# A change to a kernel

A Trainium2 kernel in raw Bass. Each change is traced through the code before it is run; then its result is given, and at the end why.

## The inputs

From the reference program:

~~~python
kernel_name = 'mk_xattn_ffn_d1_seqx_r4_cf50e4'
~~~

The reference program's inputs, by name, type and shape:

~~~text
x: float32 [2, 1024, 256]
ctx_1024: float32 [2, 77, 256]
mask_1xSxS2_ff0: float32 [1, 1024, 77]
L0_xattn_kernel_q: float32 [256, 256]
L0_xattn_bias_q: float32 [256]
L0_xattn_kernel_k: float32 [256, 256]
L0_xattn_bias_k: float32 [256]
L0_xattn_kernel_v: float32 [256, 256]
L0_xattn_bias_v: float32 [256]
L0_ffn_gate_w: float32 [256, 32]
L0_ffn_shared_gate_w: float32 [256, 512]
L0_ffn_shared_up_w: float32 [256, 512]
L0_ffn_shared_down_w: float32 [512, 256]
L0_ffn_routed_gate_w: float32 [32, 256, 512]
L0_ffn_routed_up_w: float32 [32, 256, 512]
L0_ffn_routed_down_w: float32 [32, 512, 256]
~~~

## The kernel

This version passes the check below. Parts that the changes do not touch are left out, as marked.

~~~python
from contextlib import ExitStack
import concourse.bass as bass
from concourse import mybir
ALU = mybir.AluOpType
ACT = mybir.ActivationFunctionType
AX = mybir.AxisListType
F32 = mybir.dt.float32
BF16 = mybir.dt.bfloat16
I32 = mybir.dt.int32
U32 = mybir.dt.uint32
P = 128
def build_cross_attention_moe(nc, x, ctx_in, mask, wq, bq, wk, bk, wv, bv, gate_w,
                              sh_gate_w, sh_up_w, sh_down_w, ex_gate_w, ex_up_w, ex_down_w, out):
    B, S, D = x.shape
    KV = ctx_in.shape[1]
    NE = gate_w.shape[1]
    FF = sh_gate_w.shape[1]
    T = B * S
    NT = T // P
    NTB = S // P
    NU = NT // 2
    KD = D // P
    KF = FF // P
    GT = 512
    QUADS = 4
    LW = P // QUADS
    MAX_CHUNKS = NE + (T - NE) // LW
    STORE = 16
    SLOTS = (MAX_CHUNKS + STORE - 1) // STORE * STORE
    DQ = D // QUADS
    RING = 8
    SORTED_RING = 4
    EPS = 1e-5
    SCALE = float(D) ** -0.5
    LOG_LW = LW.bit_length() - 1
    assert D == 256 and KD == 2 and GT == 4 * P and NE % RING == 0 and FF == 512
    assert SLOTS < P
    x_t = x.rearrange("b s d -> (b s) d").rearrange("(i p) d -> p i d", p=P)
    out_t = out.rearrange("b s d -> (b s) d").rearrange("(i p) d -> p i d", p=P)
    sorted_rows = nc.dram_tensor("sorted_rows", [T, D], F32, kind="Internal").ap()
    sorted_t = sorted_rows.rearrange("(i p) d -> p i d", p=P)
    slot_rows = nc.dram_tensor("slot_rows", [SLOTS * LW, D], F32, kind="Internal").ap()
    slot_c = slot_rows.rearrange("(c t) (a d) -> c a t d", t=LW, a=QUADS)
    with ExitStack() as st:
        def sb(name, shape, dt=F32):
            return st.enter_context(nc.sbuf_tensor(name, shape, dt))
        def sem(name):
            return st.enter_context(nc.semaphore(name))
        bank = [st.enter_context(nc.psum_tensor(f"bank{i}", [P, 512], F32)) for i in range(8)]
        ident = sb("ident", [P, P])
        before = sb("before", [P, P], BF16)
# ... lines 52 to 59 left out
        taken = [0]
        def carve(parts, *shape):
            n = 1
            for s_ in shape:
                n *= s_
            a = taken[0]
            taken[0] += n
            assert taken[0] <= 2 * KF * GT
            view = h_place[0:parts, a:a + n]
            if len(shape) == 2:
                view = view.rearrange("p (a b) -> p a b", a=shape[0])
            return view
# ... lines 72 to 78 left out
        kT = carve(P, KD, B * KV)
        bq_wide = carve(P, KD, P)
        mask_sb = carve(P, NTB, KV)
        bq_row = sb("bq_row", [1, D])
        bk_row = sb("bk_row", [1, D])
        bv_row = sb("bv_row", [1, D])
        v_sb = sb("v_sb", [KV, B, D])
        qk = sb("qk", [P, KD, B * KV])
        bias_k = sb("bias_k", [P, B * KV])
        late = sb("late", [P, 3 * KD * GT + 2 * 4 * D + B * NTB * KV])
        y_all = late[:, 0:SLOTS * DQ].rearrange("p (c d) -> p c d", c=SLOTS)
        xnT_first = late[:, 0:3 * KD * GT].rearrange("p (g k t) -> p g k t", g=3, k=KD)
        at = 3 * KD * GT
        pairT = late[:, at:at + 4 * D].rearrange("p (a b c d) -> p a b c d", a=2, b=2, c=KD)
        sorted_own = late[:, at + 4 * D:at + 8 * D].rearrange("p (a d) -> p a d", a=4)
        mask_flat = late[:, at + 8 * D:at + 8 * D + B * NTB * KV]
        mask_b = mask_flat.rearrange("p (b i k) -> p b i k", b=B, i=NTB)
        assert SLOTS * DQ <= at + 8 * D + B * NTB * KV
        x1 = sb("x1", [P, NT, D])
        xs_flat = sb("xs_flat", [P, KD * (T + LW)])
        xn = xs_flat[:, 0:NT * D].rearrange("p (i d) -> p i d", i=NT)
        xsT = xs_flat[:].rearrange("p (k t) -> p k t", k=KD)
        tot_first = late[:, at:at + 4 * D].rearrange("p (w e i) -> p w e i", w=2, e=NE)
        tot, first = tot_first[:, 0], tot_first[:, 1]
        probs = sb("probs", [P, 6, KV])
        pT = sb("pT", [KV, 2, 2, P])
        stats1 = sb("stats1", [P, NT, 6])
        stats2 = sb("stats2", [P, NT, 6])
        mv1 = sb("mv1", [P, NT, 2])
        mv2 = sb("mv2", [P, NT, 2])
        var1 = sb("var1", [P, NT])
        var2 = sb("var2", [P, NT])
# ... lines 111 to 117 left out
        def xnT_of(g):
            return xnT_last if g == 3 else xnT_first[:, g]
# ... lines 120 to 139 left out
        begin = sb("begin", [1, P], I32)
# ... lines 141 to 143 left out
        shg = sb("shg", [P, KD, FF])
        shu = sb("shu", [P, KD, FF])
        shd = sb("shd", [P, KF, D])
        ring_gu = sb("ring_gu", [P, RING, 2, KD, FF])
        ring_d = sb("ring_d", [P, RING, KF, D])
        taken[0] = 0
        gated_s = carve(P, P)
        hT = carve(P, P)
        x_c = sb("x_c", [P, KD, LW])
        y_t = xn
        sorted_pair = [sorted_own[:, 0:2], sorted_own[:, 2:4]] + [
            late[:, at + 2 * D * b:at + 2 * D * (b + 1)].rearrange("p (t d) -> p t d", t=2) for b in (0, 1)]
        x_in = [sem(f"x_in{g}") for g in range(4)]
        ctx_q_in = sem("ctx_q_in")
        k_bias_in = sem("k_bias_in")
        v_in = sem("v_in")
        mask_in = sem("mask_in")
        gate_in = sem("gate_in")
# ... lines 162 to 167 left out
        y_stored = sem("y_stored")
# ... lines 169 to 174 left out
        prep_act = sem("prep_act")
# ... lines 176 to 204 left out
        xsT_ready = sem("xsT_ready")
        table_ready = sem("table_ready")
        sh_gu = sem("sh_gu")
        sh_tanh = sem("sh_tanh")
        sh_h = sem("sh_h")
        sh_down = sem("sh_down")
        residual_ready = sem("residual_ready")
        x1_part = sem("x1_part")
        x0_part = sem("x0_part")
        x1_used = sem("x1_used")
        begin_ready = sem("begin_ready")
        g_done = sem("g_done")
        u_done = sem("u_done")
        silu_done = sem("silu_done")
        h_ready = sem("h_ready")
        down_done = sem("down_done")
        y_ready = sem("y_ready")
        sum_ready = sem("sum_ready")
        pool_waited = sem("pool_waited")
        PARTS = "p (t n) -> p t n"
        FLAT = "p a b -> p (a b)"
        FREE1 = 1
        EARLY_PARTS = {t: t - 7 for t in range(7, NU + 6)}
        LATE = len(EARLY_PARTS)
        def shared_banks(n):
            if n == 3 * KF:
                return bank[4], bank[5]
            return (bank[6], bank[7]) if n < 2 * KF or n % 2 else (bank[2], bank[3])
        def chunk_count(eng):
            return eng.value_load(chunk_end[0:1, NE - 1:NE], min_val=NE, max_val=MAX_CHUNKS)
        def block_count(eng):
            return eng.value_load(block_n[0:1, 0:1], min_val=(NE - 1) // STORE, max_val=(MAX_CHUNKS - 1) // STORE)
        block = st.enter_context(nc.Block())
        @block.sync
        def _(sp):
            def load_gate_up(e, s):
                sp.dma_start(ring_gu[:, s, 0], ex_gate_w[bass.ds(e, 1)].rearrange("a (k p) f -> p (a k) f", p=P)).then_inc(gu_in[s], 16)
                sp.dma_start(ring_gu[:, s, 1], ex_up_w[bass.ds(e, 1)].rearrange("a (k p) f -> p (a k) f", p=P)).then_inc(gu_in[s], 16)
            def load_down(e, s):
                sp.dma_start(ring_d[:, s], ex_down_w[bass.ds(e, 1)].rearrange("a (m p) d -> p (a m) d", p=P)).then_inc(d_in[s], 16)
            def load_rows(dst, src, done):
                sp.dma_start(dst, src.rearrange("(k p) d -> p k d", p=P)).then_inc(done, 16)
            def load_bias(dst, src, done):
                sp.dma_start(dst[:], src.rearrange("(a d) -> a d", a=1)).then_inc(done, 16)
            sp.dma_start(ctx_sb, ctx_in.rearrange("b k d -> k b d")).then_inc(ctx_q_in, 16)
            load_rows(wq_sb, wq, ctx_q_in)
            load_rows(wk_sb, wk, k_bias_in)
            load_bias(bk_row, bk, k_bias_in)
            load_bias(bq_row, bq, k_bias_in)
            sp.dma_start(x1[:, 0:4], x_t[:, 0:4]).then_inc(x_in[0], 16)
            load_rows(wv_sb, wv, v_in)
            load_bias(bv_row, bv, v_in)
            sp.dma_start(mask_sb, mask[0].rearrange("(i p) k -> p i k", p=P)).then_inc(mask_in, 16)
            for g in range(1, 4):
                sp.dma_start(x1[:, 4 * g:4 * g + 4], x_t[:, 4 * g:4 * g + 4]).then_inc(x_in[g], 16)
            sp.dma_start(gate_sb[:], gate_w.rearrange("(k p) e -> p k e", p=P)).then_inc(gate_in, 16)
            sp.dma_start(shg[:], sh_gate_w.rearrange("(k p) f -> p k f", p=P)).then_inc(shared_in, 16)
            sp.dma_start(shu[:], sh_up_w.rearrange("(k p) f -> p k f", p=P)).then_inc(shared_in, 16)
            sp.dma_start(shd[:], sh_down_w.rearrange("(m p) d -> p m d", p=P)).then_inc(shared_in, 16)
            for s in range(RING):
                load_gate_up(s, s)
                load_down(s, s)
            sp.wait_ge(consts, 9)
            sp.dma_start(slot_rows[NE * LW:].rearrange("(p r) d -> p r d", p=P),
                         zeros[:].to_broadcast([P, (SLOTS - NE) * LW // P, D])).then_inc(zeros_out, 16)
            sp.wait_ge(scattered, 16 * NT)
            sp.wait_ge(slot_ready, 2)
            for u in range(NU):
                b = u % SORTED_RING
                if u >= SORTED_RING:
                    sp.wait_ge(sortedT_done, u - SORTED_RING + 1)
                sp.dma_start(sorted_pair[b], sorted_t[:, 2 * u:2 * u + 2]).then_inc(sorted_in[b], 16)
            sp.wait_ge(table_ready, 2)
            with sp.Fori(0, NE // RING - 1) as it:
                for s in range(RING):
                    e = RING * it + s
                    end = sp.value_load(chunk_end[0:1, bass.ds(e, 1)], min_val=1, max_val=MAX_CHUNKS)
                    sp.wait_ge(u_done, end + FREE1)
                    load_gate_up(e + RING, s)
                    sp.wait_ge(down_done, end)
                    load_down(e + RING, s)
            for u in range(NU):
                sp.wait_ge(sum_ready, u + 1)
                sp.dma_start(out_t[:, 2 * u:2 * u + 2], x1[:, 2 * u:2 * u + 2]).then_inc(out_done, 16)
            sp.wait_ge(out_done, 16 * NU)
        @block.gpsimd
        def _(pool):
            steps = [0]
            def step(ins):
                steps[0] += 1
                ins.then_inc(pool_step, 1)
                pool.wait_ge(pool_step, steps[0])
            g_ = nc.gpsimd
            step(g_.memset(ident[:], 0.0))
            g_.affine_select(out=ident[:], in_=ident[:], compare_op=ALU.not_equal, fill=1.0, base=0,
                             pattern=[[-1, P]], channel_multiplier=1).then_inc(consts, 1)
            g_.memset(ones_row[:], 1.0).then_inc(consts, 1)
            g_.memset(power[:], -0.5).then_inc(consts, 1)
            g_.memset(zeros[:], 0.0).then_inc(consts, 1)
            pool.wait_ge(consts, 4)
            def rstd_1(g):
                a = 4 * g
                pool.wait_ge(ln1_stats, 4 * g + 4)
                step(g_.tensor_scalar(var1[:, a:a + 4], mv1[:, a:a + 4, 1], EPS, None, ALU.add))
                step(g_.tensor_tensor(rstd1[:, a:a + 4], var1[:, a:a + 4], power[:, 0:4], ALU.pow))
                step(g_.tensor_tensor(shift1[:, a:a + 4], mv1[:, a:a + 4, 0], rstd1[:, a:a + 4], ALU.mult))
                g_.tensor_scalar(shift1[:, a:a + 4], shift1[:, a:a + 4], -1.0, None, ALU.mult).then_inc(rstd1_ready, 1)
            rstd_1(0)
            rstd_1(1)
            g_.memset(ones_bf[:], 1.0).then_inc(consts, 1)
            step(g_.memset(before[:], 0.0))
            g_.affine_select(out=before[:], in_=before[:], compare_op=ALU.is_ge, fill=1.0, base=0,
                             pattern=[[-1, P]], channel_multiplier=1).then_inc(consts, 1)
            g_.iota(iota_row[:], pattern=[[1, P]], base=0, channel_multiplier=0,
                    allow_small_or_imprecise_dtypes=True).then_inc(consts, 1)
            g_.iota(iota_p[:], pattern=[[0, 1]], base=0, channel_multiplier=1,
                    allow_small_or_imprecise_dtypes=True).then_inc(consts, 1)
            g_.memset(ones_scan[:], 1.0).then_inc(consts, 1)
            rstd_1(2)
            rstd_1(3)
            def rstd_2(u):
                a = 2 * u
                pool.wait_ge(ln2_stats, 2 * u + 2)
                step(g_.tensor_scalar(var2[:, a:a + 2], mv2[:, a:a + 2, 1], EPS, None, ALU.add))
                g_.tensor_tensor(rstd2[:, a:a + 2], var2[:, a:a + 2], power[:, 0:2], ALU.pow).then_inc(rstd2_ready, 1)
            def scores(u):
                a = 2 * u
                pool.wait_ge(tanh_ready, u + 1)
                g_.tensor_scalar(score[:, a:a + 2], half_tanh[:, a:a + 2], 0.5, 0.5, ALU.mult, ALU.add).then_inc(score_ready, 1)
            for t in range(4, NU + 7):
                if 0 <= t - 4 < NU:
                    rstd_2(t - 4)
                if 0 <= t - 7 < NU:
                    scores(t - 7)
            pool.wait_ge(xs_ready, NT)
            pool.wait_ge(pos_ready, 1)
            for i in range(NT):
                g_.indirect_dma_start(
                    out=sorted_rows, out_offset=bass.IndirectOffsetOnAxis(ap=pos[:, i:i + 1], axis=0),
                    in_=xn[:, i, :], in_offset=None).then_inc(scattered, 16)
            pool.wait_ge(scattered, 16 * NT)
            g_.memset(xsT[:, :, T:T + LW], 0.0).then_inc(xsT_ready, 1)
            pool.wait_ge(table_ready, 2)
            pool.wait_ge(begin_ready, 1)
            pool.wait_ge(xsT_ready, NU + 1)
            n_chunks = chunk_count(pool)
            blocks = block_count(pool)
            with pool.Fori(0, n_chunks) as c:
                col = pool.value_load(begin[0:1, bass.ds(c, 1)], min_val=0, max_val=T)
                pool.wait_ge(x1_used, c + FREE1)
                g_.tensor_copy(x_c[:, 1], xsT[:, 1, bass.ds(col, LW)]).then_inc(x1_part, 1)
                pool.wait_ge(u_done, c + FREE1)
                g_.tensor_copy(x_c[:, 0], xsT[:, 0, bass.ds(col, LW)]).then_inc(x0_part, 1)
            pool.wait_ge(y_stored, QUADS * 16 * (blocks + 1))
            pool.sem_inc(pool_waited, 1)
            for i in range(NT):
                g_.indirect_dma_start(
                    out=y_t[:, i, :], out_offset=None, in_=slot_rows,
                    in_offset=bass.IndirectOffsetOnAxis(ap=slot_i[:, i:i + 1], axis=0)).then_inc(y_in[i // 2], 16)
        @block.vector
        def _(dve):
            v = nc.vector
            steps = [0]
            def step(ins):
                steps[0] += 1
                ins.then_inc(dve_step, 1)
                dve.wait_ge(dve_step, steps[0])
            def layer_stats(u, stats, mv, done):
                a = 2 * u
                steps[0] += 1
                v.bn_stats(stats[:, a], x1[:, a]).then_inc(dve_step, 1)
                step(v.bn_stats(stats[:, a + 1], x1[:, a + 1]))
                for i in (a, a + 1):
                    v.bn_aggr(mv[:, i], stats[:, i]).then_inc(done, 1)
            def stage_mask(u):
                a = 2 * u
                dve.wait_ge(logits_ready, u + 1)
                c = 2 * (u % 3)
                if u >= 3:
                    dve.wait_ge(probsT_done, u - 2)
                step(v.tensor_tensor(probs[:, c:c + 2], bank[1][:, 0:2 * KV].rearrange(PARTS, t=2),
                                     mask_b[:, a // NTB, a % NTB:a % NTB + 2], ALU.add))
                v.tensor_reduce(nmax[:, a:a + 2], probs[:, c:c + 2], AX.X, ALU.max, negate=True).then_inc(scores_ready, 1)
            def stage_x1(u):
                a = 2 * u
                dve.wait_ge(probs_ready, 2 * u + 2)
                step(v.reciprocal(rsum[:, a:a + 2], psum_p[:, a:a + 2]))
                dve.wait_ge(av_ready, u + 1)
                dve.wait_ge(xn_ready, 2 * u + 2)
                for j in (0, 1):
                    v.scalar_tensor_tensor(out=x1[:, a + j], in0=bank[3][:, j * D:(j + 1) * D],
                                           scalar=rsum[:, a + j:a + j + 1], in1=x1[:, a + j],
                                           op0=ALU.mult, op1=ALU.add).then_inc(x1_ready, 1)
                dve.wait_ge(x1_ready, 2 * u + 2)
                layer_stats(u, stats2, mv2, ln2_stats)
            def stage_xn2(u):
                a = 2 * u
                dve.wait_ge(rstd2_ready, u + 1)
                dve.wait_ge(normT_done, u + 1)
                for i in (a, a + 1):
                    v.tensor_scalar(xn[:, i], x1[:, i], mv2[:, i, 0:1], rstd2[:, i:i + 1],
                                    ALU.subtract, ALU.mult).then_inc(xn2_ready, 1)
            def stage_top(u):
                a = 2 * u
                dve.wait_ge(gate_ready, u + 1)
                for j in (0, 1):
                    g = bank[5][:, j * NE:(j + 1) * NE]
                    step(v.max(top8[:, a + j], g))
                    v.max_index(idx8[:, a + j], top8[:, a + j], g).then_inc(top_ready, 1)
            def shared_h(n):
                h = h_s[:, n // KF % 2, n % KF]
                g, u = shared_banks(n)
                dve.wait_ge(sh_tanh, n + 1)
                step(v.scalar_tensor_tensor(out=h, in0=h, scalar=1.0, in1=g[:], op0=ALU.add, op1=ALU.mult))
                v.scalar_tensor_tensor(out=h, in0=h, scalar=0.5, in1=u[:], op0=ALU.mult, op1=ALU.mult).then_inc(sh_h, 1)
            def shared_residual(w):
                dve.wait_ge(sh_down, w + 1)
                rows = x1[:, 2 * w:2 * w + 2]
                v.tensor_tensor(rows, bank[4 + w % 2][:].rearrange(PARTS, t=2), rows, ALU.add).then_inc(residual_ready, 1)
            dve.wait_ge(prep_pe, 1)
            v.tensor_copy(ctxT.rearrange("p k n -> p (k n)"), bank[6][:, 0:KD * B * KV]).then_inc(prep_dve, 1)
            for u in (0, 1):
                dve.wait_ge(x_in[0], 16)
                layer_stats(u, stats1, mv1, ln1_stats)
            dve.wait_ge(prep_pe, 4)
            v.tensor_copy(kT.rearrange("p k n -> p (k n)"), bank[5][:, 0:KD * B * KV]).then_inc(prep_dve, 1)
# ... lines 431 to 479 left out
            steps[0] += 1
            v.tensor_tensor_scan(chunk_cum[:], ones_scan[:, 0:NE], chunk_f[:], 0.0, ALU.mult, ALU.add).then_inc(dve_step, 1)
            step(v.scalar_tensor_tensor(out=padding[:], in0=chunk_f[:], scalar=float(LW), in1=count_f[:],
                                        op0=ALU.mult, op1=ALU.subtract))
# ... lines 484 to 493 left out
            v.scalar_tensor_tensor(out=begin_f[:], in0=iota_p[:], scalar=float(LW), in1=begin_f[:],
                                   op0=ALU.mult, op1=ALU.subtract).then_inc(slot_ready, 1)
            step(v.tensor_scalar(block_n[:], chunk_cum[0:1, NE - 1:NE], -1.0, None, ALU.add))
            step(v.tensor_scalar(block_n[:], block_n[:], STORE.bit_length() - 1, None, ALU.arith_shift_right))
# ... lines 498 to 500 left out
            shared_residual(1)
            for n in range(LATE, 3 * KF):
                shared_h(n)
            for w in range(2, NU - 2):
                shared_residual(w)
            dve.wait_ge(begin_done, 1)
            v.tensor_scalar(begin[:], bank[1][0:1, 0:P], float(T), None, ALU.min).then_inc(begin_ready, 1)
            def gated(c):
                dve.wait_ge(silu_done, c + 1 + FREE1)
                dve.wait_ge(u_done, c + 1 + FREE1)
                v.tensor_tensor(hT, gated_s, bank[1][:, 0:P], ALU.mult).then_inc(h_ready, 1)
            def take_y(c):
                v.tensor_copy(y_all[:, bass.ds(c, 1)].rearrange("p c d -> p (c d)"), bank[2][:, 0:DQ]).then_inc(y_ready, 1)
            n_chunks = chunk_count(dve)
            shared_h(3 * KF)
            gated(0)
            with dve.Fori(1, n_chunks) as c:
                dve.wait_ge(down_done, c)
                gated(c)
                take_y(c - 1)
            dve.wait_ge(down_done, n_chunks)
            take_y(n_chunks - 1)
            for n in range(3 * KF + 1, 4 * KF):
                shared_h(n)
            for u in range(NU):
                if u >= NU - 2:
                    shared_residual(u)
# ... lines 528 to 531 left out
        def _(act):
            a_ = nc.scalar
            act.wait_ge(prep_pe, 2)
            a_.copy(wqT.rearrange("p k n -> p (k n)"), bank[7][:]).then_inc(prep_act, 1)
            act.wait_ge(prep_pe, 3)
            a_.copy(bq_wide.rearrange("p k n -> p (k n)"), bank[4][:, 0:KD * P]).then_inc(prep_act, 1)
            def normalise(u):
                act.wait_ge(rstd1_ready, u // 2 + 1)
                for i in (0, 1):
                    n = 2 * u + i
                    a_.activation(xn[:, n], x1[:, n], ACT.Identity, bias=shift1[:, n:n + 1],
                                  scale=rstd1[:, n:n + 1]).then_inc(xn_ready, 1)
            def keep_normT(u):
                act.wait_ge(normT_done, u + 1)
                if u >= 2:
                    act.wait_ge(logits_ready, u - 1)
                a_.copy(pairT[:, u % 2].rearrange("p j k c -> p (j k c)"), bank[0][:]).then_inc(pairT_ready, 1)
            def exponentials(u):
                act.wait_ge(scores_ready, u + 1)
                for i in (2 * u, 2 * u + 1):
                    p_i = probs[:, 2 * (u % 3) + i % 2]
                    a_.activation(p_i, p_i, ACT.Exp, bias=nmax[:, i:i + 1],
                                  accum_out=psum_p[:, i:i + 1]).then_inc(probs_ready, 1)
            def keep_probsT(u):
                act.wait_ge(probsT_done, u + 1)
                if u >= 2:
                    act.wait_ge(av_ready, u - 1)
                a_.copy(pT[:, u % 2].rearrange("p j c -> p (j c)"), bank[2][0:KV, 0:2 * P]).then_inc(pT_ready, 1)
            def keep_norm2T(u):
                act.wait_ge(norm2T_done, u + 1)
                a_.copy(xnT_of(u // 2)[:, :, 2 * P * (u % 2):2 * P * (u % 2 + 1)].rearrange("p k (j c) -> p j k c", j=2),
                        bank[4][:].rearrange("p (j k c) -> p j k c", j=2, k=KD)).then_inc(xnT_ready, 1)
            def top_tanh(u):
                act.wait_ge(top_ready, 2 * u + 2)
                a_.activation(half_tanh[:, 2 * u:2 * u + 2], top8[:, 2 * u:2 * u + 2, 0], ACT.Tanh,
                              scale=0.5).then_inc(tanh_ready, 1)
            act.wait_ge(prep_pe, 6)
            a_.mul(qk[:].rearrange("p k n -> p (k n)"), bank[2][:, 0:KD * B * KV], SCALE).then_inc(prep_act, 1)
            normalise(0)
            act.wait_ge(prep_pe, 7)
            a_.copy(v_sb[:].rearrange("p k n -> p (k n)"), bank[3][0:KV, 0:B * D]).then_inc(prep_act, 1)
            def scaled(u):
                act.wait_ge(score_ready, u + 1)
                act.wait_ge(norm2T_done, u + 1)
                for n in (2 * u, 2 * u + 1):
                    a_.activation(xn[:, n], xn[:, n], ACT.Copy, scale=score[:, n:n + 1]).then_inc(xs_ready, 1)
            def shared_tanh(n):
                act.wait_ge(sh_gu, n + 1)
                if n % KF == 0 and n >= 2 * KF:
                    act.wait_ge(sh_down, 2 * (n // KF - 2) + 2)
                a_.activation(h_s[:, n // KF % 2, n % KF], shared_banks(n)[0][:], ACT.Tanh, scale=0.5).then_inc(sh_tanh, 1)
            for t in range(1, NU + 8):
                if 0 <= t - 3 < NU:
# ... lines 585 to 599 left out
            for n in range(LATE, 3 * KF):
                shared_tanh(n)
            act.wait_ge(xsT_ready, 1)
            for u in range(NU):
                act.wait_ge(sortedT_done, u + 1)
                a_.copy(xsT[:, :, 2 * P * u:2 * P * (u + 1)].rearrange("p k (j c) -> p j k c", j=2),
                        bank[6 + u % 2][:].rearrange("p (j k c) -> p j k c", j=2, k=KD)).then_inc(xsT_ready, 1)
            def silu(c):
                act.wait_ge(g_done, c + 1)
                act.wait_ge(h_ready, c + FREE1)
                a_.activation(gated_s, bank[0][:, 0:P], ACT.Silu).then_inc(silu_done, 1)
            def store_y(b, a):
                act.dma_start(slot_c[bass.ds(STORE * b, STORE), a].rearrange("c t d -> t c d"),
                              y_all[a * LW:(a + 1) * LW, bass.ds(STORE * b, STORE)]).then_inc(y_stored, 16)
            act.wait_ge(table_ready, 2)
            n_chunks = chunk_count(act)
            blocks = block_count(act)
            shared_tanh(3 * KF)
            act.wait_ge(zeros_out, 16)
            for j in range(STORE):
                silu(j)
            with act.Fori(1, blocks) as b:
                for j in range(STORE):
                    silu(STORE * b + j)
                    if j == 2:
                        act.wait_ge(y_ready, STORE * b + FREE1)
                    if j % 4 == 2:
                        store_y(b - 1, j // 4)
            with act.Fori(STORE * blocks, n_chunks) as c:
                silu(c)
            act.wait_ge(y_ready, STORE * blocks + FREE1)
            for a in range(QUADS):
                store_y(blocks - 1, a)
            act.wait_ge(y_ready, n_chunks + FREE1)
            for a in range(QUADS):
                store_y(blocks, a)
            for n in range(3 * KF + 1, 4 * KF):
                shared_tanh(n)
        @block.tensor
        def _(pe):
            te = nc.tensor
            for credit in (y_ready, silu_done, h_ready, x1_used, u_done):
                pe.sem_inc(credit, FREE1)
            pe.wait_ge(consts, 3)
            pe.wait_ge(ctx_q_in, 16 * 2)
            for k in range(KD):
                for b in range(B):
                    c = (k * B + b) * KV
                    ins = te.transpose(bank[6][:, c:c + KV], ctx_sb[:, b, k * P:(k + 1) * P], ident[0:KV, 0:KV])
# ... lines 649 to 666 left out
            pe.wait_ge(prep_dve, 2)
            pe.wait_ge(prep_act, 2)
            for dk in range(KD):
                ins = te.matmul(bank[1][:, 0:B * KV], bq_wide[:, dk], kT[:, dk], start=(dk == 0), stop=(dk == KD - 1))
# ... lines 671 to 683 left out
            def transpose_pair(dst, src, a, done):
                for j in (0, 1):
                    for k in range(KD):
                        c = (j * KD + k) * P
                        ins = te.transpose(dst[:, c:c + P], src[:, a + j, k * P:(k + 1) * P], ident[:])
                ins.then_inc(done, 1)
            def norm_transposes(u):
                pe.wait_ge(xn_ready, 2 * u + 2)
                if u:
                    pe.wait_ge(pairT_ready, u)
                transpose_pair(bank[0], xn, 2 * u, normT_done)
            def logits(u):
                pe.wait_ge(pairT_ready, u + 1)
                if u:
                    pe.wait_ge(scores_ready, u)
                b = 2 * u // NTB
                for j in (0, 1):
                    for k in range(KD):
                        for h in (0, 1):
                            r = slice(h * 64, h * 64 + 64)
                            ins = te.matmul(bank[1][r, j * KV:(j + 1) * KV], pairT[:, u % 2, j, k, r],
                                            qk[:, k, b * KV:(b + 1) * KV], start=(k == 0), stop=(k == KD - 1))
                ins.then_inc(logits_ready, 1)
            def probs_transposes(u):
                pe.wait_ge(probs_ready, 2 * u + 2)
                if u:
                    pe.wait_ge(pT_ready, u)
                for j in (0, 1):
                    ins = te.transpose(bank[2][0:KV, j * P:(j + 1) * P], probs[:, 2 * (u % 3) + j], ident[:])
                ins.then_inc(probsT_done, 1)
            def attend(u):
                pe.wait_ge(pT_ready, u + 1)
                if u:
                    pe.wait_ge(x1_ready, 2 * u)
                for j in (0, 1):
                    ins = te.matmul(bank[3][:, j * D:(j + 1) * D], pT[:, u % 2, j], v_sb[:, 2 * u // NTB],
                                    start=True, stop=True)
                ins.then_inc(av_ready, 1)
            def norm2_transposes(u):
                pe.wait_ge(xn2_ready, 2 * u + 2)
                if u:
                    pe.wait_ge(xnT_ready, u)
                transpose_pair(bank[4], xn, 2 * u, norm2T_done)
            def gates(u):
                pe.wait_ge(xnT_ready, u + 1)
                if u:
                    pe.wait_ge(top_ready, 2 * u)
                for j in (0, 1):
                    for k in range(KD):
                        for h in range(4):
                            c = (2 * (u % 2) + j) * P + h * 32
                            ins = te.matmul(bank[5][h * 32:h * 32 + 32, j * NE:(j + 1) * NE], xnT_of(u // 2)[:, k, c:c + 32],
                                            gate_sb[:, k], start=(k == 0), stop=(k == KD - 1))
                ins.then_inc(gate_ready, 1)
            pe.wait_ge(prep_act, 4)
            pe.wait_ge(prep_dve, 4)
            def shared_up(n):
                g, m = n // KF, n % KF
                if 1 <= n < 2 * KF:
                    pe.wait_ge(sh_h, n)
                elif n > 2 * KF:
                    pe.wait_ge(sh_h, n - 1)
                pe.wait_ge(xnT_ready, 2 * g + 2)
                for w, dst in zip((shg, shu), shared_banks(n)):
                    for k in range(KD):
                        ins = te.matmul(dst[:], w[:, k, m * P:(m + 1) * P], xnT_of(g)[:, k],
                                        start=(k == 0), stop=(k == KD - 1))
                ins.then_inc(sh_gu, 1)
            def shared_down(w):
                pe.wait_ge(sh_h, KF * (w // 2 + 1))
                if w >= 2:
                    pe.wait_ge(residual_ready, w - 1)
                for j in (0, 1):
                    c = (2 * (w % 2) + j) * P
                    for m in range(KF):
                        ins = te.matmul(bank[4 + w % 2][:, j * D:(j + 1) * D], h_s[:, w // 2 % 2, m, c:c + P],
                                        shd[:, m], start=(m == 0), stop=(m == KF - 1))
                ins.then_inc(sh_down, 1)
# ... lines 762 to 782 left out
            te.matmul(bank[0][:], before[:], onehot[:].rearrange("p i e -> p (i e)"), start=True, stop=True)
            te.matmul(bank[1][:], ones_bf[:], onehot[:].rearrange("p i e -> p (i e)"), start=True, stop=True).then_inc(ranks_ready, 1)
            shared_down(0)
            shared_down(1)
# ... lines 787 to 791 left out
            def sorted_transposes(u):
                b = u % SORTED_RING
                pe.wait_ge(sorted_in[b], 16 * (u // SORTED_RING + 1))
                if u >= 2:
                    pe.wait_ge(xsT_ready, u)
                transpose_pair(bank[6 + u % 2], sorted_pair[b], 0, sortedT_done)
            for u in range(SORTED_RING):
                sorted_transposes(u)
            shared_down(5)
            pe.wait_ge(slot_ready, 2)
            te.matmul(bank[1][0:1, 0:P], begin_f[:], ident[:], start=True, stop=True).then_inc(begin_done, 1)
            for u in range(SORTED_RING, NU):
                sorted_transposes(u)
            pe.wait_ge(residual_ready, NU - 2)
            shared_up(3 * KF)
            def gate_up(c, s):
                def part(w, k):
                    for m in range(KF):
                        for q in range(QUADS):
                            r = slice(q * LW, (q + 1) * LW)
                            ins = te.matmul(bank[w][r, m * LW:(m + 1) * LW],
                                            ring_gu[:, s, w, k, m * P + q * LW:m * P + (q + 1) * LW], x_c[:, k],
                                            start=(k == 1 and m == 0), stop=(k == 0), skip_group_check=True)
                    return ins
                pe.wait_ge(x1_part, c + 1)
                pe.wait_ge(silu_done, c + FREE1)
                part(0, 1)
                pe.wait_ge(h_ready, c + FREE1)
                part(1, 1).then_inc(x1_used, 1)
                pe.wait_ge(x0_part, c + 1)
                part(0, 0).then_inc(g_done, 1)
                part(1, 0).then_inc(u_done, 1)
            def down_of(n, s):
                pe.wait_ge(h_ready, n + FREE1)
                pe.wait_ge(y_ready, n)
                for m in range(KF):
                    for a in range(QUADS):
                        ins = te.matmul(bank[2][a * LW:(a + 1) * LW, 0:DQ], hT[:, m * LW:(m + 1) * LW],
                                        ring_d[:, s, m, a * DQ:(a + 1) * DQ],
                                        start=(m == 0), stop=(m == KF - 1))
                ins.then_inc(down_done, 1)
            pe.wait_ge(table_ready, 2)
            n_chunks = chunk_count(pe)
            with pe.Fori(0, NE // RING) as it:
                for s in range(RING):
                    e = RING * it + s
                    if s == 0:
# ... lines 839 to 842 left out
                    if s:
                        down_of(c0, s - 1)
                    else:
                        with pe.If(it > 0):
                            down_of(c0, RING - 1)
                    pe.wait_ge(d_in[s], 16 * it + 16)
                    with pe.If(c0 + 1 < end):
                        with pe.Fori(c0 + 1, end) as c:
                            gate_up(c, s)
                            down_of(c, s)
                        pe.nop()
                    c0 = end
            down_of(n_chunks, RING - 1)
            shared_up(3 * KF + 1)
            pe.wait_ge(y_ready, n_chunks + FREE1)
            shared_up(3 * KF + 2)
            shared_up(3 * KF + 3)
            shared_down(6)
            shared_down(7)
    return nc
_INS = ["x", "ctx_1024", "mask_1xSxS2_ff0", "L0_xattn_kernel_q", "L0_xattn_bias_q", "L0_xattn_kernel_k",
        "L0_xattn_bias_k", "L0_xattn_kernel_v", "L0_xattn_bias_v", "L0_ffn_gate_w",
        "L0_ffn_shared_gate_w", "L0_ffn_shared_up_w", "L0_ffn_shared_down_w",
        "L0_ffn_routed_gate_w", "L0_ffn_routed_up_w", "L0_ffn_routed_down_w"]
def kernel(**inputs):
# ... lines 868 to 873 left out
    for name in _INS:
        a = _np.ascontiguousarray(inputs[name])
        arrays[f"in_{name}_dram"] = a
        args.append(nc.dram_tensor(f"in_{name}_dram", a.shape, _mybir.dt.from_np(a.dtype), kind="ExternalInput").ap())
    shape = inputs["x"].shape
    args.append(nc.dram_tensor("out_0_dram", shape, _mybir.dt.float32, kind="ExternalOutput").ap())
# ... lines 880 to 883 left out
~~~

## The check

Each version is built for the chip and then run in the instruction-level simulator with its race detector on. The run must end, and the outputs must be finite and agree with the reference within bounds. A version can fail by a data race, a semaphore race, a deadlock, NaN or inf, wrong values, a read of memory that it has not written, or a refusal by the build. The simulator fills memory that was never written with NaN and refuses most reads of bytes that still belong to an earlier tile. The race detector takes semaphore waits and drains, with what follows from them, as order. Queue order serves between TensorE's matmuls and transposes, except in the row-tile case below; on another engine it does not order a compute instruction's write after an earlier compute instruction's read, whatever the distance. It also counts as data races, when nothing orders them, two engines on one PSUM bank and 32-partition quadrant, reads included; two matmuls from different row tiles of one tiling mode into one bank and quadrant; and two Pool instructions in which different Q7 cores both read or both write the same 16 partitions, the cores being counted from each operand's start partition. A wait on an engine's compute instruction covers its earlier compute instructions. Most reads of SBUF or PSUM bytes last written under another tensor's name are refused, padding included.

## Change 1, to the kernel above

~~~diff
--- before.py
+++ after.py
@@ -22,12 +22,12 @@
     KD = D // P
     KF = FF // P
     GT = 512
-    QUADS = 4
-    LW = P // QUADS
+    HALVES = 2
+    LW = P // HALVES
     MAX_CHUNKS = NE + (T - NE) // LW
-    STORE = 16
+    STORE = 8
     SLOTS = (MAX_CHUNKS + STORE - 1) // STORE * STORE
-    DQ = D // QUADS
+    FH, DH = FF // HALVES, D // HALVES
     RING = 8
     SORTED_RING = 4
     EPS = 1e-5
@@ -40,7 +40,7 @@
     sorted_rows = nc.dram_tensor("sorted_rows", [T, D], F32, kind="Internal").ap()
     sorted_t = sorted_rows.rearrange("(i p) d -> p i d", p=P)
     slot_rows = nc.dram_tensor("slot_rows", [SLOTS * LW, D], F32, kind="Internal").ap()
-    slot_c = slot_rows.rearrange("(c t) (a d) -> c a t d", t=LW, a=QUADS)
+    slot_c = slot_rows.rearrange("(c t) (a d) -> c a t d", t=LW, a=HALVES)
     with ExitStack() as st:
         def sb(name, shape, dt=F32):
             return st.enter_context(nc.sbuf_tensor(name, shape, dt))
@@ -82,26 +82,35 @@
         bq_row = sb("bq_row", [1, D])
         bk_row = sb("bk_row", [1, D])
         bv_row = sb("bv_row", [1, D])
-        v_sb = sb("v_sb", [KV, B, D])
-        qk = sb("qk", [P, KD, B * KV])
+        LATE_WORDS = SLOTS * DH
+        late = sb("late", [P, LATE_WORDS])
+        late_taken = [0]
+        def until_routed(parts, *shape):
+            n = 1
+            for s_ in shape:
+                n *= s_
+            a = late_taken[0]
+            late_taken[0] += n
+            assert late_taken[0] <= LATE_WORDS
+            return late[0:parts, a:a + n]
+        y_all = late[:, 0:SLOTS * DH].rearrange("p (c d) -> p c d", c=SLOTS)
+        xnT_first = until_routed(P, 3, KD, GT).rearrange("p (g k t) -> p g k t", g=3, k=KD)
+        pair_flat = until_routed(P, 2, 2, KD, P)
+        pairT = pair_flat.rearrange("p (a b c d) -> p a b c d", a=2, b=2, c=KD)
+        sorted_own = until_routed(P, 4, D).rearrange("p (a d) -> p a d", a=4)
+        mask_flat = until_routed(P, B, NTB, KV)
+        mask_b = mask_flat.rearrange("p (b i k) -> p b i k", b=B, i=NTB)
+        probs = until_routed(P, 6, KV).rearrange("p (a k) -> p a k", a=6)
+        pT = until_routed(KV, 2, 2, P).rearrange("p (a b c) -> p a b c", a=2, b=2)
+        v_sb = until_routed(KV, B, D).rearrange("p (b d) -> p b d", b=B)
+        qk = until_routed(P, KD, B * KV).rearrange("p (k n) -> p k n", k=KD)
         bias_k = sb("bias_k", [P, B * KV])
-        late = sb("late", [P, 3 * KD * GT + 2 * 4 * D + B * NTB * KV])
-        y_all = late[:, 0:SLOTS * DQ].rearrange("p (c d) -> p c d", c=SLOTS)
-        xnT_first = late[:, 0:3 * KD * GT].rearrange("p (g k t) -> p g k t", g=3, k=KD)
-        at = 3 * KD * GT
-        pairT = late[:, at:at + 4 * D].rearrange("p (a b c d) -> p a b c d", a=2, b=2, c=KD)
-        sorted_own = late[:, at + 4 * D:at + 8 * D].rearrange("p (a d) -> p a d", a=4)
-        mask_flat = late[:, at + 8 * D:at + 8 * D + B * NTB * KV]
-        mask_b = mask_flat.rearrange("p (b i k) -> p b i k", b=B, i=NTB)
-        assert SLOTS * DQ <= at + 8 * D + B * NTB * KV
         x1 = sb("x1", [P, NT, D])
         xs_flat = sb("xs_flat", [P, KD * (T + LW)])
         xn = xs_flat[:, 0:NT * D].rearrange("p (i d) -> p i d", i=NT)
         xsT = xs_flat[:].rearrange("p (k t) -> p k t", k=KD)
-        tot_first = late[:, at:at + 4 * D].rearrange("p (w e i) -> p w e i", w=2, e=NE)
+        tot_first = pair_flat.rearrange("p (w e i) -> p w e i", w=2, e=NE)
         tot, first = tot_first[:, 0], tot_first[:, 1]
-        probs = sb("probs", [P, 6, KV])
-        pT = sb("pT", [KV, 2, 2, P])
         stats1 = sb("stats1", [P, NT, 6])
         stats2 = sb("stats2", [P, NT, 6])
         mv1 = sb("mv1", [P, NT, 2])
@@ -147,12 +156,12 @@
         ring_gu = sb("ring_gu", [P, RING, 2, KD, FF])
         ring_d = sb("ring_d", [P, RING, KF, D])
         taken[0] = 0
-        gated_s = carve(P, P)
-        hT = carve(P, P)
-        x_c = sb("x_c", [P, KD, LW])
+        x_c = carve(P, KD, LW)
+        h_r = carve(P, FH)
+        hT = carve(P, KF // HALVES, P)
         y_t = xn
         sorted_pair = [sorted_own[:, 0:2], sorted_own[:, 2:4]] + [
-            late[:, at + 2 * D * b:at + 2 * D * (b + 1)].rearrange("p (t d) -> p t d", t=2) for b in (0, 1)]
+            pair_flat[:, 2 * D * b:2 * D * (b + 1)].rearrange("p (t d) -> p t d", t=2) for b in (0, 1)]
         x_in = [sem(f"x_in{g}") for g in range(4)]
         ctx_q_in = sem("ctx_q_in")
         k_bias_in = sem("k_bias_in")
@@ -209,14 +218,13 @@
         sh_h = sem("sh_h")
         sh_down = sem("sh_down")
         residual_ready = sem("residual_ready")
-        x1_part = sem("x1_part")
-        x0_part = sem("x0_part")
-        x1_used = sem("x1_used")
-        begin_ready = sem("begin_ready")
+        x_ready = sem("x_ready")
         g_done = sem("g_done")
         u_done = sem("u_done")
         silu_done = sem("silu_done")
         h_ready = sem("h_ready")
+        hT_done = sem("hT_done")
+        hT_ready = sem("hT_ready")
         down_done = sem("down_done")
         y_ready = sem("y_ready")
         sum_ready = sem("sum_ready")
@@ -279,9 +287,9 @@
                 for s in range(RING):
                     e = RING * it + s
                     end = sp.value_load(chunk_end[0:1, bass.ds(e, 1)], min_val=1, max_val=MAX_CHUNKS)
-                    sp.wait_ge(u_done, end + FREE1)
+                    sp.wait_ge(u_done, HALVES * end)
                     load_gate_up(e + RING, s)
-                    sp.wait_ge(down_done, end)
+                    sp.wait_ge(down_done, HALVES * end)
                     load_down(e + RING, s)
             for u in range(NU):
                 sp.wait_ge(sum_ready, u + 1)
@@ -345,17 +353,8 @@
             pool.wait_ge(scattered, 16 * NT)
             g_.memset(xsT[:, :, T:T + LW], 0.0).then_inc(xsT_ready, 1)
             pool.wait_ge(table_ready, 2)
-            pool.wait_ge(begin_ready, 1)
-            pool.wait_ge(xsT_ready, NU + 1)
-            n_chunks = chunk_count(pool)
             blocks = block_count(pool)
-            with pool.Fori(0, n_chunks) as c:
-                col = pool.value_load(begin[0:1, bass.ds(c, 1)], min_val=0, max_val=T)
-                pool.wait_ge(x1_used, c + FREE1)
-                g_.tensor_copy(x_c[:, 1], xsT[:, 1, bass.ds(col, LW)]).then_inc(x1_part, 1)
-                pool.wait_ge(u_done, c + FREE1)
-                g_.tensor_copy(x_c[:, 0], xsT[:, 0, bass.ds(col, LW)]).then_inc(x0_part, 1)
-            pool.wait_ge(y_stored, QUADS * 16 * (blocks + 1))
+            pool.wait_ge(y_stored, HALVES * 16 * (blocks + 1))
             pool.sem_inc(pool_waited, 1)
             for i in range(NT):
                 g_.indirect_dma_start(
@@ -504,21 +503,28 @@
             for w in range(2, NU - 2):
                 shared_residual(w)
             dve.wait_ge(begin_done, 1)
-            v.tensor_scalar(begin[:], bank[1][0:1, 0:P], float(T), None, ALU.min).then_inc(begin_ready, 1)
+            step(v.tensor_scalar(begin[:], bank[1][0:1, 0:P], float(T), None, ALU.min))
+            def take_x(c):
+                col = dve.value_load(begin[0:1, bass.ds(c, 1)], min_val=0, max_val=T)
+                dve.wait_ge(u_done, HALVES * c)
+                v.tensor_copy(x_c, xsT[:, :, bass.ds(col, LW)]).then_inc(x_ready, 1)
             def gated(c):
-                dve.wait_ge(silu_done, c + 1 + FREE1)
-                dve.wait_ge(u_done, c + 1 + FREE1)
-                v.tensor_tensor(hT, gated_s, bank[1][:, 0:P], ALU.mult).then_inc(h_ready, 1)
+                dve.wait_ge(silu_done, c + 1)
+                dve.wait_ge(u_done, HALVES * (c + 1))
+                v.tensor_tensor(h_r, h_r, bank[1][:, 0:FH], ALU.mult).then_inc(h_ready, 1)
             def take_y(c):
-                v.tensor_copy(y_all[:, bass.ds(c, 1)].rearrange("p c d -> p (c d)"), bank[2][:, 0:DQ]).then_inc(y_ready, 1)
+                dve.wait_ge(down_done, HALVES * (c + 1))
+                v.tensor_copy(y_all[:, bass.ds(c, 1)].rearrange("p c d -> p (c d)"), bank[4][:, 0:DH]).then_inc(y_ready, 1)
             n_chunks = chunk_count(dve)
+            dve.wait_ge(xsT_ready, NU + 1)
+            take_x(0)
             shared_h(3 * KF)
+            take_x(1)
             gated(0)
             with dve.Fori(1, n_chunks) as c:
-                dve.wait_ge(down_done, c)
+                take_x(c + 1)
                 gated(c)
                 take_y(c - 1)
-            dve.wait_ge(down_done, n_chunks)
             take_y(n_chunks - 1)
             for n in range(3 * KF + 1, 4 * KF):
                 shared_h(n)
@@ -566,10 +572,10 @@
                 a_.activation(half_tanh[:, 2 * u:2 * u + 2], top8[:, 2 * u:2 * u + 2, 0], ACT.Tanh,
                               scale=0.5).then_inc(tanh_ready, 1)
             act.wait_ge(prep_pe, 6)
-            a_.mul(qk[:].rearrange("p k n -> p (k n)"), bank[2][:, 0:KD * B * KV], SCALE).then_inc(prep_act, 1)
+            a_.mul(qk.rearrange("p k n -> p (k n)"), bank[2][:, 0:KD * B * KV], SCALE).then_inc(prep_act, 1)
             normalise(0)
             act.wait_ge(prep_pe, 7)
-            a_.copy(v_sb[:].rearrange("p k n -> p (k n)"), bank[3][0:KV, 0:B * D]).then_inc(prep_act, 1)
+            a_.copy(v_sb.rearrange("p k n -> p (k n)"), bank[3][0:KV, 0:B * D]).then_inc(prep_act, 1)
             def scaled(u):
                 act.wait_ge(score_ready, u + 1)
                 act.wait_ge(norm2T_done, u + 1)
@@ -605,9 +611,13 @@
                 a_.copy(xsT[:, :, 2 * P * u:2 * P * (u + 1)].rearrange("p k (j c) -> p j k c", j=2),
                         bank[6 + u % 2][:].rearrange("p (j k c) -> p j k c", j=2, k=KD)).then_inc(xsT_ready, 1)
             def silu(c):
-                act.wait_ge(g_done, c + 1)
-                act.wait_ge(h_ready, c + FREE1)
-                a_.activation(gated_s, bank[0][:, 0:P], ACT.Silu).then_inc(silu_done, 1)
+                act.wait_ge(g_done, HALVES * (c + 1))
+                act.wait_ge(hT_done, c)
+                a_.activation(h_r, bank[0][:, 0:FH], ACT.Silu).then_inc(silu_done, 1)
+            def keep_hT(c):
+                act.wait_ge(hT_done, c + 1)
+                act.wait_ge(down_done, HALVES * c)
+                a_.copy(hT.rearrange(FLAT), bank[3][:, 0:FH]).then_inc(hT_ready, 1)
             def store_y(b, a):
                 act.dma_start(slot_c[bass.ds(STORE * b, STORE), a].rearrange("c t d -> t c d"),
                               y_all[a * LW:(a + 1) * LW, bass.ds(STORE * b, STORE)]).then_inc(y_stored, 16)
@@ -618,28 +628,30 @@
             act.wait_ge(zeros_out, 16)
             for j in range(STORE):
                 silu(j)
+                keep_hT(j)
             with act.Fori(1, blocks) as b:
                 for j in range(STORE):
                     silu(STORE * b + j)
-                    if j == 2:
+                    keep_hT(STORE * b + j)
+                    if j == 1:
                         act.wait_ge(y_ready, STORE * b + FREE1)
-                    if j % 4 == 2:
+                    if j in (1, 4):
                         store_y(b - 1, j // 4)
             with act.Fori(STORE * blocks, n_chunks) as c:
                 silu(c)
+                keep_hT(c)
             act.wait_ge(y_ready, STORE * blocks + FREE1)
-            for a in range(QUADS):
+            for a in range(HALVES):
                 store_y(blocks - 1, a)
             act.wait_ge(y_ready, n_chunks + FREE1)
-            for a in range(QUADS):
+            for a in range(HALVES):
                 store_y(blocks, a)
             for n in range(3 * KF + 1, 4 * KF):
                 shared_tanh(n)
         @block.tensor
         def _(pe):
             te = nc.tensor
-            for credit in (y_ready, silu_done, h_ready, x1_used, u_done):
-                pe.sem_inc(credit, FREE1)
+            pe.sem_inc(y_ready, FREE1)
             pe.wait_ge(consts, 3)
             pe.wait_ge(ctx_q_in, 16 * 2)
             for k in range(KD):
@@ -805,31 +817,31 @@
             pe.wait_ge(residual_ready, NU - 2)
             shared_up(3 * KF)
             def gate_up(c, s):
-                def part(w, k):
-                    for m in range(KF):
-                        for q in range(QUADS):
-                            r = slice(q * LW, (q + 1) * LW)
-                            ins = te.matmul(bank[w][r, m * LW:(m + 1) * LW],
-                                            ring_gu[:, s, w, k, m * P + q * LW:m * P + (q + 1) * LW], x_c[:, k],
-                                            start=(k == 1 and m == 0), stop=(k == 0), skip_group_check=True)
-                    return ins
-                pe.wait_ge(x1_part, c + 1)
-                pe.wait_ge(silu_done, c + FREE1)
-                part(0, 1)
-                pe.wait_ge(h_ready, c + FREE1)
-                part(1, 1).then_inc(x1_used, 1)
-                pe.wait_ge(x0_part, c + 1)
-                part(0, 0).then_inc(g_done, 1)
-                part(1, 0).then_inc(u_done, 1)
+                pe.wait_ge(x_ready, c + 1)
+                for w, done in ((0, g_done), (1, u_done)):
+                    for k in range(KD):
+                        for a in range(HALVES):
+                            ins = te.matmul(bank[w][a * LW:(a + 1) * LW, 0:FH], x_c[:, k],
+                                            ring_gu[:, s, w, k, a * FH:(a + 1) * FH],
+                                            start=(k == 0), stop=(k == KD - 1))
+                            if k == KD - 1:
+                                ins.then_inc(done, 1)
             def down_of(n, s):
-                pe.wait_ge(h_ready, n + FREE1)
+                pe.wait_ge(hT_ready, n)
                 pe.wait_ge(y_ready, n)
                 for m in range(KF):
-                    for a in range(QUADS):
-                        ins = te.matmul(bank[2][a * LW:(a + 1) * LW, 0:DQ], hT[:, m * LW:(m + 1) * LW],
-                                        ring_d[:, s, m, a * DQ:(a + 1) * DQ],
+                    mh, mp = m // (KF // HALVES), m % (KF // HALVES)
+                    for a in range(HALVES):
+                        ins = te.matmul(bank[4][a * LW:(a + 1) * LW, 0:DH], hT[:, mp, mh * LW:(mh + 1) * LW],
+                                        ring_d[:, s, m, a * DH:(a + 1) * DH],
                                         start=(m == 0), stop=(m == KF - 1))
-                ins.then_inc(down_done, 1)
+                        if m == KF - 1:
+                            ins.then_inc(down_done, 1)
+            def h_transposes(c):
+                pe.wait_ge(h_ready, c + 1)
+                for m in range(KF // HALVES):
+                    ins = te.transpose(bank[3][:, m * P:(m + 1) * P], h_r[:, m * P:(m + 1) * P], ident[:])
+                ins.then_inc(hT_done, 1)
             pe.wait_ge(table_ready, 2)
             n_chunks = chunk_count(pe)
             with pe.Fori(0, NE // RING) as it:
@@ -846,17 +858,22 @@
                         with pe.If(it > 0):
                             down_of(c0, RING - 1)
                     pe.wait_ge(d_in[s], 16 * it + 16)
+                    if s == 0:
+                        pe.wait_ge(sh_h, 3 * KF + 1)
+                    h_transposes(c0)
                     with pe.If(c0 + 1 < end):
                         with pe.Fori(c0 + 1, end) as c:
                             gate_up(c, s)
                             down_of(c, s)
+                            h_transposes(c)
                         pe.nop()
                     c0 = end
             down_of(n_chunks, RING - 1)
             shared_up(3 * KF + 1)
-            pe.wait_ge(y_ready, n_chunks + FREE1)
+            pe.wait_ge(hT_ready, n_chunks)
             shared_up(3 * KF + 2)
             shared_up(3 * KF + 3)
+            pe.wait_ge(y_ready, n_chunks + FREE1)
             shared_down(6)
             shared_down(7)
     return nc
~~~

### Trace

1. Hunks in order.
   - Constants: LW 32 to 64, STORE 16 to 8, DQ=64 to FH=256 and DH=128.
   - `slot_c`: `a` runs over 2.
   - `late`: sized SLOTS*DH; probs, pT, v_sb and qk move into it; `pair_flat` names the shared part.
   - `x_c`, `h_r`, `hT` are carved at offset 0 of `h_place`.
   - Semaphores: x_ready, hT_done, hT_ready are new; x1_part, x0_part, x1_used, begin_ready go.
   - SP: thresholds doubled. Pool: the copy loop goes.
   - DVE: take_x is new; gated and take_y change. ACT: keep_hT is new; the store points change.
   - PE: credits cut to y_ready; gate_up, down_of (now bank 4) and h_transposes (bank 3); end waits moved.

2. Shapes. GT=4P, four groups and `assert ... FF == 512` give KF=4. Four x1 loads of four tiles suggest NT=16, T=2048, NU=8. tot_first fills 4*D=1024 words as 2*NE*16, so NE=32. MAX_CHUNKS = 32+2016//64 = 63; SLOTS = 64 < 128. LATE_WORDS = 8192. The old assert with SLOTS=96 needed 6144 <= 5120 + B*NTB*KV, so KV >= 64; with B=2, the inputs' KV=77 fits. until_routed takes 3072+1024+1024+1232+462+512+512+308 = 8146, so its assert holds.

3. Does the chunk maths agree? gate_up: stationary `x_c[:, k]` [128,64], moving [128,256], output bank[w] partitions 64a.., 256 columns: token t of half a, feature 256a+f. Transpose m of h_r gives hT[f, m, 64a+t] = feature 256a+128m+f. down_of uses mh=m//2, mp=m%2: feature 256mh+128mp+f = 128m+f, matching ring_d m. The output is [64,128] per half, matching slot_c and `y_all[a * LW:(a + 1) * LW]`. The halves lie in different quadrants, so each half's start clears only its own bits, by the Trainium skill's PSUM page. Every matmul has K=128, so there are no differing row tiles. The values agree.

4. Can gate_up(c+1) overwrite bank 1 before gated(c) reads it? x_ready for c+1 precedes gated(c) on DVE, so that wait does not cover it. PE issues `h_transposes(c)` first, with `pe.wait_ge(h_ready, c + 1)`. gated(c) itself follows silu(c), so bank 0 is covered too.

5. x_c: take_x(c) waits u_done 2c, which means both halves of gate_up(c-1) are finished. First write: the bytes belong to h_s half 0, last read by shared_down(4) and (5); DVE has waited begin_done, issued after shared_down(5). shared_h(12) uses half 1. xsT: `dve.wait_ge(xsT_ready, NU + 1)` covers eight ACT copies and the Pool memset. begin is closed by `step(...)` before value_load.

6. h_r, bank 3 and hT. silu(c) waits hT_done c, so the previous transposes have read h_r. h_transposes(c) writes bank 3 after down_of(c), which waits hT_ready c, so keep_hT(c-1) has read it. keep_hT(c) waits down_done 2c, which means chunk c-1's down matmuls have read hT. For c=0 bank 3 was last read by shared_h(10), earlier on DVE than gated(0).

7. Bank 4. shared_up(12) writes 4 and 5; shared_h(12) reads them. The first down_of, n=1, follows the s==0 `pe.wait_ge(sh_h, 3 * KF + 1)`. Later, y_ready n (credit 1) means take_y(n-2) is done. At the end shared_up(14) uses banks 2 and 3 after hT_ready n_chunks; shared_down(6) uses bank 4 after y_ready n_chunks+1. Closed.

8. Deadlock? Trip c=1: take_x(2) needs gate_up(1), which needs x_ready 2, from take_x(1) before gated(0). gated(1) needs silu(1), after hT_done 1. take_y(0) needs down_of(1), which needs hT_ready 1. At c=8, ACT has issued silu(9) and keep_hT(9) when it waits y_ready 9, that is take_y(7), in DVE trip 8 after gated(8). That needs nothing further from ACT. Last trip: take_x(n_chunks) reads begin[n_chunks], index at most 63, clipped to T, whose columns are zeroed; its u_done wait is 2*n_chunks, which is reached. No cycle.

9. Credits: silu_done, h_ready and u_done lose theirs, and every printed wait on them is now without FREE1. y_ready keeps one: PE increments before anything DVE can add, since take_y waits on PE. SP's thresholds are 2*end, which PE reaches. y_stored: blocks+1 blocks times 2 DMAs times 16, and j in (1,4) gives a=0,1.

10. Do take_y's writes into late race with old users? qk, v_sb, pT, xnT_first and sorted_pair are last read by PE before down_done. mask_b and probs uses reach PE through scores_ready and probs_ready. Ordered, and all under the name late.

11. The last store_y reads all eight slots of block `blocks`, including slots from n_chunks up that take_y never wrote. Are those bytes written by someone? Words 0 to 6813 (slots 0 to 52 and the start of 53) are full-partition buffers. pT sits at 6814 to 7325, slots 53 to 57, and v_sb at 7326 to 7837, slots 57 to 61, both only on partitions 0 to 76; words 8146 to 8191, the end of slot 63, have no earlier owner. If n_chunks is 49 to 55, the a=1 store reads partitions 77 to 127 of tail slots that nobody wrote there, unless n_chunks reaches 56 exactly. The old layout covered every stored word; here that guarantee is gone.

12. Does n_chunks reach 49? Each of 32 experts has about 64 tokens, so the sum of ceil(count/64) is about 32 plus half of 32, near 48. With n_chunks at most 48, blocks is at most 5 and the last slot is 47: everything is written. Step 11 thus depends on the drawn routing, which is not printed. A skewed count distribution has its median below the mean, which leans slightly to 48 or fewer.

13. Space: late grows 7360 bytes and xs_flat 256; removed are 2048+1232+1848+2048+256 = 7432. Net growth is about 184 bytes; the full total cannot be formed, as many tensors are left out.

14. zeros: (64-32)*64 = 2048 rows = 128*16, and ACT waits zeros_out before storing. The block count shifts by 3, matching STORE=8.

15. Synchronisation closes everywhere printed. The riskiest accesses are bank 1 under gate_up(c+1), closed by h_ready before the transposes, and the tail slots of the last store, closed only if n_chunks is 48 or fewer (or 56). The forecast leans to a pass, with a read of unwritten late bytes as the chief alternative.

Verdict before the run: it passes the check (chance of passing: 62 in 100).

### Result

The version read memory that it had not written, or went out of bounds.

~~~text
RuntimeError: Attempt to read data for sbuf tensor late (id: 19) accessed memory that's partially uninitialized
~~~

## Trying a fix

Step 11 found it: the message's `late` (id 19) is the buffer that `store_y` reads, and "partially uninitialized" fits tail slots on `pT` and `v_sb` partitions or without an owner. The draw likely leaves n_chunks above 48. Those words need one early write before their owners.

~~~diff
--- before.py
+++ after.py
@@ -102,4 +102,5 @@
         mask_b = mask_flat.rearrange("p (b i k) -> p b i k", b=B, i=NTB)
         probs = until_routed(P, 6, KV).rearrange("p (a k) -> p a k", a=6)
+        late_tail = late_taken[0]
         pT = until_routed(KV, 2, 2, P).rearrange("p (a b c) -> p a b c", a=2, b=2)
         v_sb = until_routed(KV, B, D).rearrange("p (b d) -> p b d", b=B)
@@ -421,4 +422,5 @@
                 rows = x1[:, 2 * w:2 * w + 2]
                 v.tensor_tensor(rows, bank[4 + w % 2][:].rearrange(PARTS, t=2), rows, ALU.add).then_inc(residual_ready, 1)
+            step(v.memset(late[:, late_tail:LATE_WORDS], 0.0))
             dve.wait_ge(prep_pe, 1)
             v.tensor_copy(ctxT.rearrange("p k n -> p (k n)"), bank[6][:, 0:KD * B * KV]).then_inc(prep_dve, 1)
~~~

The memset writes words 6814 to 8191 on all partitions, so every stored slot has data. ACT writes `qk` and `v_sb` only after `prep_pe` 6 and 7, which likely follow PE's wait for `prep_dve` 2, and `pT` later still. `step` orders the memset before `take_y`. No space is added. The remaining risks are a left-out early use of `late` or another fault hidden behind this one. Chance of passing: 84 in 100.

The patched version passed the check.

The pass confirms that unwritten words of `late` from 6814 up were the fault; the version was not run on a chip. With the patch each stored slot holds written data, but the last store still sends the slots past `n_chunks`, now partly as zeros. No result should use those rows, so the patch in effect only quiets the check. It also zeroes words that `qk`, `pT` and `v_sb` fill anyway, and makes DVE wait once at its start. Clipping the last store to `n_chunks` would be another place. The order before ACT's writes rests partly on left-out lines, as the forecast says.

## Why change 1 failed

The deciding rule is the check's: a DMA such as this store may not read memory that nothing has written. The last `store_y(blocks, a)` sends whole blocks, while `take_y` fills only slots below `n_chunks`. Before the change `pT` and `v_sb` were tensors of their own, and `assert SLOTS * DQ <= ...` kept `y_all` within full-partition tenants of `late`.

On a chip the stray rows likely do no harm: they land in slots past `n_chunks`, which the token gather should never index. The lines that build `slot_i` are left out.

The trace in hindsight. Step 11 found the real place, and step 12 then discounted it: "the sum of ceil(count/64) is about 32 plus half of 32, near 48", leaning to 48 or fewer. That estimate sat on the very boundary, was no bound, and its skew argument had no printed count behind it; `max_val=MAX_CHUNKS` allows 63. The safe reading was that the code does not guarantee a writer for every slot past 52 (`mask_flat` and `probs` fill slots 48 to 52 on all partitions); step 11 itself says that the old guarantee is gone.

Step 11's range was also short. After 56, counts of 57 to 63 fail again, because the last block then reads slots 56 to 63. Step 15's "48 or fewer (or 56)" has it right.

To carry over. When a store sends whole blocks from a buffer that is filled only up to a runtime count, check that every byte up to the block's end has some writer on every partition that the store reads; judge this by the count's allowed range, not by its expected value.
